# Linear attention with depthwise convolution, then a gated selective-scan block

A Trainium2 kernel in raw Bass, and a series of changes to it. Each change is traced through the code, then its result is given.

The kernel takes eight images of 128 channels by 16x16 pixels through group norm, rotary linear attention with a depthwise 5x5 convolution, and then a gated state-space scan with its own norms and projections. Each engine runs its own program, cut into chains named `weights`, `front`, `mid`, `tail` and `back`, whose `yield` numbers place steps within a period; `unit` steps handle the eight scan groups. SyncE moves most constants in, routes copies through DRAM scratch into `V4`, `XN4`, `Bs` and `Cs`, and copies `parts` straight into `R`. TensorE writes PSUM tensors `F0` to `F3`, `Y`, `D` and `DU`, ScalarE and VectorE turn them into SBUF tensors, many of them in two copies indexed by `j`, and GpSimd works on SBUF tensors alone. Dependencies between engines, and between dependent steps of one engine, are carried by counted semaphores such as `v_shifted`, `f3_read` or `xk_ready`.

## The kernel

This version passes the check below. Parts that the changes do not touch are left out, as marked.

~~~python
from contextlib import ExitStack
import concourse.bass as bass
from concourse import mybir
F32 = mybir.dt.float32
BF16 = mybir.dt.bfloat16
ALU = mybir.AluOpType
ACT = mybir.ActivationFunctionType
AX_X = mybir.AxisListType.X
P = 128
B, C, H, W = 8, 128, 16, 16
T = H * W
HEADS, HD = 8, 16
Q, CM = 4, 32
DI, DS, DCONV, DTR = 64, 16, 4, 2
GROUPS, DD = 8, 8
KS, PAD = 5, 2
WP = W + 2 * PAD
PATCH = ((0, 0), (0, 1), (0, 3), (1, 3))
PLACES = ((0, 0), (0, 1), (1, -1), (1, 1), (2, 0), (3, -1), (3, 1), (4, 0))
ROUNDS = len(PLACES)
SHIFTS = [y * WP + x for y, x in PATCH]
GN_EPS = LN_EPS = 1e-5
NPARTS = 3
def columns(widths):
    at, out = 0, {}
    for name, width in widths:
        out[name] = (at, width)
        at += width
    return out, at
W0, W0_COLS = columns([("wqkvo", 4 * C), ("bqkvo", 4), ("wlepe", Q * ROUNDS), ("blepe", 1), ("wproj", C),
                       ("bproj", 1), ("cos", T), ("sin", T)])
W1, W1_COLS = columns([("lnw", 1), ("lnb", 1), ("wxp", DI), ("wz", DI), ("convw", DI), ("convb", 1),
                       ("wBC", 2 * 2 * DS), ("wdt_in", P), ("wdt_out", P), ("bdt", 1), ("alog", GROUPS), ("D", 1),
                       ("wout", 2 * P), ("pw", C), ("pb", 1), ("skip", 1)])
CC, CC_COLS = columns([("group", P), ("ident", P), ("head", P), ("headq", P), ("rot", P), ("groupsum", P), ("center", P),
                       ("mean", P), ("half", P), ("eps", 1), ("zeps", 1), ("pick", 4 * P), ("place", P),
                       ("ident32", CM)])
def block_kernel(nc, x, w0, w1, cc, out):
    with ExitStack() as ctx:
        def sb(name, shape, dt=F32):
            return ctx.enter_context(nc.sbuf_tensor(name, shape, dt))
        sems = {}
        def S(name):
            if name not in sems:
                sems[name] = ctx.enter_context(nc.semaphore(name))
            return sems[name]
        X = sb("X", [P, B, T])
# ... lines 48 to 50 left out
                                    (("gavg", 2), ("gnv", 1), ("gln", 1), ("grs", 1), ("gsq", 1)))
        wpatch = sb("wpatch", [P, Q * ROUNDS, CM])
        wtap = sb("wtap", [P, DI])
        wdt = sb("wdt", [P, P])
        negA0, negA = sb("negA0", [P, GROUPS]), sb("negA", [P, GROUPS])
        bout = sb("bout", [P, 1])
        dsel = sb("dsel", [P, 4, CM])
        pick = sb("pick", [P, 4, P], BF16)
        xg0, e_qk, r_qk = sb("xg0", [P, T]), sb("e_qk", [P, 2, T]), sb("r_qk", [P, 2, T])
        QK, kraw = sb("QK", [P, 2, T]), sb("kraw", [P, T])
        qsum, Mq, nmx, Ex, sumE, rE, ksum, Mk = (sb(n, [P, w]) for n, w in (
            ("qsum", 1), ("Mq", P), ("nmx", 1), ("Ex", T), ("sumE", 1), ("rE", 1), ("ksum", 1), ("Mk", P)))
        vS, oS = sb("vS", [P, T]), [sb(f"oS_{j}", [P, T]) for j in range(2)]
# ... lines 64 to 66 left out
        QKR = [sb(f"QKR_{j}", [P, 2, T]) for j in range(2)]
        lz, zS = sb("lz", [P, T]), [sb(f"zS_{j}", [P, T]) for j in range(2)]
        KVT, KVM = sb("KVT", [P, 4, P]), [sb(f"KVM_{j}", [P, P]) for j in range(2)]
# ... lines 70 to 73 left out
        XN = [sb(f"XN_{j}", [P, DCONV - 1 + T]) for j in range(2)]
# ... lines 75 to 79 left out
        Z = sb("Z", [P, 2, 2 * T])
        parts = [sb(f"part{i}", [P, 2, 2 * T], BF16) for i in range(NPARTS)]
        R = [sb(f"R_{j}", [NPARTS * 32, 2, 2, 2, 2 * T], BF16) for j in range(2)]
        bc = sb("bc", [2 * 2 * DS, 2 * T])
        Bs = [sb(f"Bs_{j}", [P, 2, 2 * T]) for j in range(2)]
        Cs = [sb(f"Cs_{j}", [P, 2, 2 * T]) for j in range(2)]
        dec = [sb(f"dec_{j}", [P, 4, T]) for j in range(4)]
        bin_ = [sb(f"bin_{j}", [P, 4 * T]) for j in range(2)]
        hst = [sb(f"hst_{j}", [P, 4 * T]) for j in range(4)]
        y2, y3 = sb("y2", [P, 2, T]), sb("y3", [P, T])
        sq2, lr2, rr2, xl2 = (sb(n, [P, T]) for n in ("sq2", "lr2", "rr2", "xl2"))
        F0, F1, F2, F3, Y, D = (ctx.enter_context(nc.psum_tensor(n, [P, 512], F32))
                                for n in ("F0", "F1", "F2", "F3", "Y", "D"))
        DU = ctx.enter_context(nc.psum_tensor("DU", [P, 2, 512], F32))
        def flat(ap):
            return ap.rearrange("p a t -> p (a t)")
        def wt(name, i=0, n=None, rows=P):
            for tile, table in ((W0s, W0), (W1s, W1), (CCs, CC)):
                if name in table:
                    a, w = table[name]
                    n = w if n is None else n
                    return tile[0:rows, a + i:a + i + n]
        def wait(eng, name, count):
            if not isinstance(count, int) or count > 0:
                eng.wait_ge(S(name), count)
        def begin(chain, b, j, at=0):
            steps = chain(b, j)
            return [steps, at + next(steps, IDLE), at]
        def segment(works, s):
            for work in works:
                while work[1] == s:
                    work[1] = work[2] + next(work[0], IDLE)
        def periods(eng, chains, start, unit, finish):
            weights, front, mid, tail, back = chains
            def run(works, last):
                for s in range(last):
                    segment(works, s)
            def period(b, j, ahead=3, behind=True):
                works = []
                if behind:
# ... lines 120 to 141 left out
        SIDES = 4
        SEGMENTS = SIDES * GROUPS
        IDLE = 100 * SEGMENTS
        PROLOGUE = ((0, 36, 67), (37, 66), (66,), (2,))
        LAG = 1
        LEAD = 2
        v_dram = nc.dram_tensor("v_scratch", [P, WP * WP + SHIFTS[-1]], F32).ap()
        xn_dram = nc.dram_tensor("xn_scratch", [P, DCONV - 1 + T], F32).ap()
        bc_dram = nc.dram_tensor("bc_scratch", [2, DS, 2 * 2 * T], F32).ap()
        x_dram = x.rearrange("b c h w -> c b (h w)")
        out_dram = out.rearrange("b c h w -> c b (h w)")
        block = ctx.enter_context(nc.Block())
        @block.sync
        def _(sp):
            sp.dma_start(X[:, 0:1, :], x_dram[:, 0:1, :]).then_inc(S("x0_loaded"), 16)
            sp.dma_start(CCs[:, 0:P], cc[:, 0:P]).then_inc(S("group_loaded"), 16)
            cc_split = CC["pick"][0]
            sp.dma_start(CCs[:, P:cc_split], cc[:, P:cc_split]).then_inc(S("cc_loaded"), 16)
            sp.dma_start(X[:, 1:, :], x_dram[:, 1:, :]).then_inc(S("x_loaded"), 16)
            sp.dma_start(CCs[:, cc_split:], cc[:, cc_split:]).then_inc(S("w1_loaded"), 16)
            sp.dma_start(W1s[:], w1).then_inc(S("w1_loaded"), 16)
            def front(b, j):
                yield 5
                sp.wait_ge(S("vpad_ready"), b + 1)
                sp.dma_start(v_dram, vpad[:]).then_inc(S("v_out"), 16)
                yield 22
                sp.wait_ge(S("v_out"), 16 * (b + 1))
                for n, off in enumerate(SHIFTS):
                    sp.dma_start(V4[CM * n:CM * n + CM, :, :],
                                 v_dram[:, off:off + WP * WP].rearrange("(q c) n -> c q n", q=Q)).then_inc(
                                     S("v_shifted"), 16)
            def mid(b, j):
                yield 23
                sp.wait_ge(S("xn_ready"), b + 1)
                sp.dma_start(xn_dram, XN[j][:]).then_inc(S("xn_out"), 16)
                yield 31
                sp.wait_ge(S("xn_out"), 16 * (b + 1))
                for k in range(DCONV):
                    sp.dma_start(XN4[CM * k:CM * k + CM, :, :],
                                 xn_dram[:, k:k + T].rearrange("(q c) t -> c q t", q=Q)).then_inc(S("xn_shifted"), 16)
            def tail(b, j):
                yield 5
                sp.wait_ge(S("bc_ready"), b + 1)
                sp.dma_start(bc_dram.rearrange("w s (h n) -> h (w s) n", h=2), bc[:]).then_inc(S("bc_out"), 16)
                yield 11
                sp.wait_ge(S("bc_out"), 16 * (b + 1))
                for which, copies in enumerate((Bs[j], Cs[j])):
                    sp.dma_start(flat(copies[:]), bc_dram[which].unsqueeze(0).broadcast_to(
                        [DD, DS, 2 * 2 * T])).then_inc(S("bc_copied"), 16)
                for i in range(NPARTS):
                    yield (14, 20, 21)[i]
                    sp.wait_ge(S(f"part{i}_ready"), b + 1)
                    for half in range(2):
                        for kg in range(2):
                            p0 = 64 * half + 32 * kg
                            sp.dma_start(R[j][32 * i:32 * i + 32, kg, :, half, :],
                                         parts[i][p0:p0 + 32, :, :]).then_inc(S("regrouped"), 16)
            def back(b, j):
                yield 29
                sp.wait_ge(S("f3_read"), b + 2)
                sp.dma_start(out_dram[:, bass.ds(b, 1), :], X[:, bass.ds(b, 1), :]).then_inc(S("stored"), 16)
            def unit(b, j, g, side, more):
                for _ in range(SIDES):
                    side()
            def weights(b, j):
                yield from ()
            periods(sp, (weights, front, mid, tail, back), lambda: None, unit, lambda: None)
            sp.wait_ge(S("stored"), 16 * B)
        @block.tensor
        def _(pe):
            mm = nc.tensor.matmul
            def setup():
                pe.wait_ge(S("group_loaded"), 16)
                averages(0, 0, 1, F0)
                pe.wait_ge(S("cc_loaded"), 16)
                pe.wait_ge(S("wqkvo_loaded"), 16)
            def averages(k, lo, hi, bank):
                pe.wait_ge(S("gin_ready"), k + 1)
                mm(bank[:, 0:2 * (hi - lo)], wt("group"), gin[:, lo:hi, :].rearrange("p b s -> p (b s)"),
                   start=True, stop=True).then_inc(S("gavg_done"), 1)
            def weights(b, j):
                yield 0
                averages(1, 1, B, F3)
                yield 0
                pe.wait_ge(S("gavg_ready"), 2)
                pe.wait_ge(S("w0_loaded"), 16)
                pe.wait_ge(S("w1_loaded"), 32)
                mm(F3[:, 0:P], wt("wdt_in", rows=DTR), wt("wdt_out", rows=DTR), start=True, stop=True)
                mm(F3[:, P:P + 1], wt("pw"), wt("lnb"), start=True, stop=True).then_inc(S("wprod_done"), 1)
            def front(b, j):
                yield 3
                pe.wait_ge(S("xg0_ready"), b + 1)
                wait(pe, "kvm_ready", b)
                for i in range(2):
                    last = mm(F0[:, T * i:T * i + T], wt("wqkvo", C * i, C), xg0[:], start=True, stop=True)
                last.then_inc(S("qk_done"), 1)
                yield 7
                pe.wait_ge(S("qk_act"), 2 * b + 2)
                for i in range(2):
                    last = mm(F0[:, T * i:T * i + T], wt("wqkvo", C * (2 + i), C), xg0[:], start=True, stop=True)
                last.then_inc(S("vo_done"), 1)
                yield 12
                pe.wait_ge(S("k_ready"), b + 1)
                pe.wait_ge(S("mq_ready"), b + 1)
                pe.wait_ge(S("o_ready"), b + 1)
                mm(F0[:, 0:T], Mq[:], kraw[:], start=True, stop=True).then_inc(S("eff_done"), 1)
                yield 20
                pe.wait_ge(S("kk_ready"), b + 1)
                mm(F0[:], wt("rot"), flat(QK[:]), start=True, stop=True).then_inc(S("rot_done"), 1)
                yield 24
                pe.wait_ge(S("mk_ready"), b + 1)
                pe.wait_ge(S("t2_ready"), b + 1)
                mm(F0[:, 0:T], Mk[:], QK[:, 0, :], start=True, stop=True).then_inc(S("den_done"), 1)
                yield 28
                pe.wait_ge(S("rope_ready"), b + 1)
                pe.wait_ge(S("lz_ready"), b + 1)
                for blk in range(2):
                    nc.tensor.transpose(F0[:, P * blk:P * blk + P], QKR[j][:, 1, P * blk:P * blk + P], wt("ident"))
                    last = nc.tensor.transpose(F0[:, 2 * P + P * blk:3 * P + P * blk], vS[:, P * blk:P * blk + P],
                                               wt("ident"))
                last.then_inc(S("kvT_done"), 1)
                yield 30
                pe.wait_ge(S("kvT_ready"), b + 1)
                for blk in range(2):
                    last = mm(F0[:, 0:P], KVT[:, blk, :], KVT[:, 2 + blk, :], start=(blk == 0), stop=(blk == 1))
                last.then_inc(S("kv_done"), 1)
            def mid(b, j):
                for n, (dy, dx) in enumerate(PLACES):
                    yield (0, 0, 0, 3, 3, 3, 4, 4)[n]
                    if n == 0:
                        pe.wait_ge(S("weights_ready"), 1)
                        pe.wait_ge(S("v_shifted"), 16 * len(SHIFTS) * (b + 1))
                        wait(pe, "xl_ready", b)
                    at = dy * WP + dx
                    for q in range(Q):
                        img = V4[:, q, at:at + H * WP].rearrange("p (h w) -> p h w", h=H)
                        last = mm(F1[CM * q:CM * q + CM, 0:T], wpatch[:, ROUNDS * q + n, :],
                                  img[:, :, 0:W],
                                  start=(n == 0), stop=(n == ROUNDS - 1))
                last.then_inc(S("lepe_done"), 1)
                yield 5
                pe.wait_ge(S("kvm_ready"), b + 1)
                pe.wait_ge(S("rope_ready"), b + 1)
                mm(F1[:, T:2 * T], KVM[j][:], QKR[j][:, 0, :], start=True, stop=True).then_inc(S("res_done"), 1)
                yield 7
                pe.wait_ge(S("u3_ready"), b + 1)
                mm(F1[:, 0:T], wt("wproj"), u3[:], start=True, stop=True).then_inc(S("proj_done"), 1)
                yield 13
                pe.wait_ge(S("gi_ready"), b + 1)
                mm(F1[:, T:T + 2], wt("groupsum"), gi[:], start=True, stop=True).then_inc(S("g2_done"), 1)
                yield 19
                pe.wait_ge(S("xg_ready"), b + 1)
                mm(F1[:, 0:T], wt("center"), xg[:], start=True, stop=True).then_inc(S("xc_done"), 1)
                yield 20
                pe.wait_ge(S("sq_ready"), b + 1)
                mm(F1[:, T:2 * T], wt("mean"), sq[:], start=True, stop=True).then_inc(S("var_done"), 1)
            def quarters(half):
                return XN4[:].rearrange("p (a h) t -> p a h t", h=2)[:, :, half, :]
            def tail(b, j):
                yield 5
                pe.wait_ge(S("xn_shifted"), 16 * DCONV * (b + 1))
                wait(pe, "bc_ready", b)
                for half in range(2):
                    last = mm(F2[DI * half:DI * half + DI, :], wtap[:], quarters(half), start=True, stop=True)
                last.then_inc(S("xp_done"), 1)
                yield 6
                pe.wait_ge(S("xs_ready"), b + 1)
                for kg in range(2):
                    for i in range(Q):
                        half, qq = divmod(i, 2)
                        last = mm(F2[CM * i:CM * i + CM, T * kg:T * kg + T], wt("wz", CM * kg, CM),
                                  XN4[:, 2 * qq + half, :], start=True, stop=True)
                last.then_inc(S("z_done"), 1)
                yield 7
                pe.wait_ge(S("f3_read"), 1)
                pe.wait_ge(S("zs_ready"), b + 1)
                mm(F2[:], wdt[:], flat(xs[j][:]), start=True, stop=True).then_inc(S("dt_done"), 1)
                yield 8
                pe.wait_ge(S("abs_ready"), b + 1)
                mm(F2[0:2 * 2 * DS, :], wt("wBC"), flat(xs[j][:]), start=True, stop=True).then_inc(S("bc_done"), 1)
            def back(b, j):
                yield 8
                pe.wait_ge(S("y2_ready"), b + 1)
                pe.wait_ge(S("f3_read"), b + 1)
                for qq in range(2):
                    last = mm(F3[:, 0:T], wt("wout", P * qq, P), y2[:, qq, :], start=(qq == 0), stop=(qq == 1))
                last.then_inc(S("wout_done"), 1)
                yield 12
                pe.wait_ge(S("y3_ready"), b + 1)
                mm(F3[:, 0:T], wt("center"), y3[:], start=True, stop=True).then_inc(S("xc2_done"), 1)
                yield 16
                pe.wait_ge(S("sq2_ready"), b + 1)
                mm(F3[:, T:2 * T], wt("mean"), sq2[:], start=True, stop=True).then_inc(S("var2_done"), 1)
                yield 24
                pe.wait_ge(S("xl2_ready"), b + 1)
                mm(F3[:, 0:T], wt("pw"), xl2[:], start=True, stop=True).then_inc(S("proj2_done"), 1)
            def broadcast_delta(u, j, g, half):
                wait(pe, "decay_ready", 2 * u + half)
                mm(D[:], pick[0:NPARTS * 32, g % 4, :], R[j][:, g // 4, 0, half, :],
                   start=True, stop=True).then_inc(S("delta_bc"), 1)
            def broadcast_du(u, j, g):
                wait(pe, "b_ready", u)
                for half in range(2):
                    last = mm(DU[:, half, :], pick[0:NPARTS * 32, g % 4, :], R[j][:, g // 4, 1, half, :],
                              start=True, stop=True)
                last.then_inc(S("du_bc"), 1)
            def collect(b, j, g):
                pe.wait_ge(S("hc_ready"), GROUPS * b + g + 1)
                if g == 0:
                    wait(pe, "y2_ready", b)
                kg = g // 4
                if g % 4 == 0:
# ... lines 354 to 387 left out
            def finish():
                for g in range(GROUPS - LAG, GROUPS):
                    collect(B - 1, 1, g)
# ... lines 391 to 393 left out
        def _(act):
            af = nc.scalar.activation
            w0_split = W0["wlepe"][0]
            act.dma_start(W0s[:, 0:w0_split], w0[:, 0:w0_split]).then_inc(S("wqkvo_loaded"), 16)
            act.dma_start(W0s[:, w0_split:], w0[:, w0_split:]).then_inc(S("w0_loaded"), 16)
            def setup():
                nc.scalar.preload_act_table_set("natural_log_exp_and_others")
                act.wait_ge(S("cc_loaded"), 16)
                deviations(0, 0, 1)
                act.wait_ge(S("wqkvo_loaded"), 16)
                act.wait_ge(S("vpad_zero"), 1)
                act.wait_ge(S("borders_zero"), 6)
            def deviations(k, lo, hi):
                act.wait_ge(S("gnv_ready"), k + 1)
                af(gln[:, lo:hi, :], gnv[:, lo:hi, :], ACT.Ln, bias=wt("eps"), scale=-1.0).then_inc(S("gln_ready"), 1)
                act.wait_ge(S("gln_ready"), k + 1)
                af(grs[:, lo:hi, :], gln[:, lo:hi, :], ACT.Exp, scale=-0.5).then_inc(S("grs_ready"), 1)
            def front(b, j):
                yield 4
                act.wait_ge(S("qk_done"), b + 1)
                for i in range(2):
                    bias, src = wt("bqkvo", i, 1), F0[:, T * i:T * i + T]
                    af(e_qk[:, i, :], src, ACT.Exp, bias=bias)
                    af(r_qk[:, i, :], src, ACT.Relu, bias=bias).then_inc(S("qk_act"), 1)
                yield 10
                act.wait_ge(S("q_ready"), b + 1)
                af(Mq[:], wt("headq"), ACT.Copy, scale=qsum[:]).then_inc(S("mq_ready"), 1)
                yield 10
                act.wait_ge(S("vo_done"), b + 1)
                wait(act, "lepe_done", b)
                af(vpad[:, 0:WP * WP].rearrange("p (h w) -> p h w", h=WP)[:, PAD:PAD + H, PAD:PAD + W],
                   F0[:, 0:T].rearrange("p (h w) -> p h w", h=H),
                   ACT.Identity, bias=wt("bqkvo", 2, 1)).then_inc(S("vpad_ready"), 1)
                yield 10
                af(vS[:], F0[:, 0:T], ACT.Identity, bias=wt("bqkvo", 2, 1))
                yield 10
                wait(act, "u3_ready", b - 1)
                af(oS[j][:], F0[:, T:2 * T], ACT.Identity, bias=wt("bqkvo", 3, 1)).then_inc(S("o_ready"), 1)
                yield 16
                act.wait_ge(S("nmx_ready"), b + 1)
                af(Ex[:], F0[:, 0:T], ACT.Exp, bias=nmx[:], accum_out=sumE[:]).then_inc(S("exp_eff"), 1)
                yield 18
                act.wait_ge(S("kk_ready"), b + 1)
                af(Mk[:], wt("head"), ACT.Copy, scale=ksum[:]).then_inc(S("mk_ready"), 1)
                yield 24
                act.wait_ge(S("den_done"), b + 1)
                wait(act, "u1_ready", b - 1)
                af(lz[:], F0[:, 0:T], ACT.Ln, bias=wt("zeps")).then_inc(S("lz_ready"), 1)
                yield 29
                act.wait_ge(S("lz_ready"), b + 1)
                af(zS[j][:], lz[:], ACT.Exp, scale=-1.0).then_inc(S("zS_ready"), 1)
                yield 29
                act.wait_ge(S("kvT_done"), b + 1)
                nc.scalar.copy(flat(KVT[:]), F0[:]).then_inc(S("kvT_ready"), 1)
            def mid(b, j):
                yield 13
                act.wait_ge(S("x1_ready"), b + 1)
                af(x1sq[:].unsqueeze(1), X[:, bass.ds(b, 1), :], ACT.Square, accum_out=gi[:, 1:2]).then_inc(
                    S("gi_ready"), 1)
                yield 17
                act.wait_ge(S("nv_ready"), b + 1)
                af(lnv[:], nv[:], ACT.Ln, bias=wt("eps"), scale=-1.0).then_inc(S("lnv_ready"), 1)
                yield 17
                act.wait_ge(S("lnv_ready"), b + 1)
                af(rs[:], lnv[:], ACT.Exp, scale=-0.5).then_inc(S("rs_ready"), 1)
                yield 18
                act.wait_ge(S("xc_done"), b + 1)
                af(sq[:], F1[:, 0:T], ACT.Square).then_inc(S("sq_ready"), 1)
                yield 21
                act.wait_ge(S("var_done"), b + 1)
                af(lr[:], F1[:, T:2 * T], ACT.Ln, bias=wt("eps")).then_inc(S("lr_ready"), 1)
                yield 23
                act.wait_ge(S("lr_ready"), b + 1)
                af(rr[:], lr[:], ACT.Exp, scale=-0.5).then_inc(S("rr_ready"), 1)
                yield 31
                act.wait_ge(S("xl_ready"), b + 1)
                wait(act, "z_done", b)
                wait(act, "xk_ready", b - 1)
                af(XN[j][:, DCONV - 1:], xl[:], ACT.Identity, bias=wt("lnb")).then_inc(S("xn_ready"), 1)
            def tail(b, j):
# ... lines 474 to 482 left out
                act.wait_ge(S("dt_done"), b + 1)
                wait(act, "delta_ready", b)
                af(rl[:], F2[:], ACT.Relu, bias=wt("bdt"))
                af(ab[:], F2[:], ACT.Abs, bias=wt("bdt")).then_inc(S("abs_ready"), 1)
                yield 7
                act.wait_ge(S("abs_ready"), b + 1)
                af(em[:], ab[:], ACT.Exp, scale=-1.0).then_inc(S("em_ready"), 1)
                yield 8
                act.wait_ge(S("em_ready"), b + 1)
                wait(act, "cor_ready", b)
                af(um1[:], em[:], ACT.Identity, bias=1.0).then_inc(S("um1_ready"), 1)
                yield 8
                af(lnu[:], em[:], ACT.Ln, bias=1.0).then_inc(S("lnu_ready"), 1)
                yield 9
                act.wait_ge(S("bc_done"), b + 1)
                wait(act, "bc_copied", 16 * 2 * b)
                wait(act, "hc_ready", GROUPS * (b - 1))
                nc.scalar.copy(bc[:], F2[0:2 * 2 * DS, :]).then_inc(S("bc_ready"), 1)
                yield 12
                act.wait_ge(S("z_delta"), b + 1)
                wait(act, "regrouped", 16 * 4 * NPARTS * b)
                nc.scalar.copy(parts[0][:], Z[:]).then_inc(S("part0_ready"), 1)
                yield 15
                act.wait_ge(S("rem_ready"), b + 1)
                nc.scalar.copy(parts[1][:], Z[:]).then_inc(S("part1_ready"), 1)
                yield 31
                wait(act, "y3_ready", b - 1)
                af(xk[j][:], XN[j][:, DCONV - 1:], ACT.Copy, scale=wt("skip")).then_inc(S("xk_ready"), 1)
            def back(b, j):
                yield 14
                act.wait_ge(S("xc2_done"), b + 1)
                af(sq2[:], F3[:, 0:T], ACT.Square).then_inc(S("sq2_ready"), 1)
                yield 17
                act.wait_ge(S("var2_done"), b + 1)
                af(lr2[:], F3[:, T:2 * T], ACT.Ln, bias=wt("eps")).then_inc(S("lr2_ready"), 1)
                yield 21
                act.wait_ge(S("lr2_ready"), b + 1)
                af(rr2[:], lr2[:], ACT.Exp, scale=-0.5).then_inc(S("rr2_ready"), 1)
            def decay(u, g, half):
                if half == 0:
                    wait(act, "h_ready", u - 3)
                act.wait_ge(S("delta_bc"), 2 * u + half + 1)
                af(dec[g % 4][:, 2 * half:2 * half + 2, 1:T], D[:].rearrange("p (q t) -> p q t", q=2)[:, :, 1:T],
                   ACT.Exp, scale=negA[:, g:g + 1]).then_inc(S("decay_ready"), 1)
# ... lines 527 to 548 left out
        def _(pool):
            tt = nc.gpsimd.tensor_tensor
            nc.gpsimd.memset(vpad[:], 0.0).then_inc(S("vpad_zero"), 1)
            for j in range(2):
                nc.gpsimd.memset(XN[j][:, 0:DCONV - 1], 0.0).then_inc(S("borders_zero"), 1)
            for tile in dec:
                nc.gpsimd.memset(tile[:, :, 0:1], 0.0).then_inc(S("borders_zero"), 1)
            pool.wait_ge(S("w0_loaded"), 16)
            def front(b, j):
                yield 19
                pool.wait_ge(S("kk_ready"), b + 1)
                tt(t1[:], QK[:], wt("cos").unsqueeze(1).broadcast_to([P, 2, T]), ALU.mult).then_inc(S("t1_ready"), 1)
                yield 25
                pool.wait_ge(S("t1_ready"), b + 1)
                pool.wait_ge(S("t2_ready"), b + 1)
                wait(pool, "res_done", b - 1)
                tt(QKR[j][:], t1[:], t2[:], ALU.add).then_inc(S("rope_ready"), 1)
            def mid(b, j):
                yield 4
                pool.wait_ge(S("u2_ready"), b + 1)
                pool.wait_ge(S("o_ready"), b + 1)
                tt(u3[:], u2[:], oS[j][:], ALU.mult).then_inc(S("u3_ready"), 1)
            def tail(b, j):
                yield 15
                pool.wait_ge(S("part0_ready"), b + 1)
                tt(Z[:], Z[:], parts[0][:], ALU.subtract).then_inc(S("rem_ready"), 1)
                yield 17
                pool.wait_ge(S("rem_ready"), b + 1)
                pool.wait_ge(S("part1_ready"), b + 1)
                tt(parts[2][:], Z[:], parts[1][:], ALU.subtract).then_inc(S("part2_ready"), 1)
            def back(b, j):
                yield from ()
            def unit(b, j, g, side, more):
                side()
                side()
                u = GROUPS * b + g
                pool.wait_ge(S("h_ready"), u + 1)
                if g == 0:
                    pool.wait_ge(S("bc_copied"), 16 * 2 * (b + 1))
                tt(hst[g % 4][:], hst[g % 4][:], flat(Cs[j][:]), ALU.mult).then_inc(S("hc_ready"), 1)
                side()
                side()
            def weights(b, j):
                yield from ()
            periods(pool, (weights, front, mid, tail, back), lambda: None, unit, lambda: None)
        @block.vector
        def _(dve):
            v = nc.vector
            def setup():
                statistics(0, 0, 1, F0)
                dve.wait_ge(S("cc_loaded"), 16)
                dve.wait_ge(S("borders_zero"), 6)
            def statistics(k, lo, hi, bank):
# ... lines 602 to 608 left out
                means = gmv[:, lo:hi, 0:1]
                v.tensor_tensor(gsq[:, lo:hi, :], means, means, ALU.mult).then_inc(S("gsq_ready"), 1)
                v.tensor_copy(gin[:, lo:hi, 0:1], means)
                dve.wait_ge(S("gsq_ready"), 2 * k + 1)
                v.tensor_tensor(gin[:, lo:hi, 1:2], gsq[:, lo:hi, :], gmv[:, lo:hi, 1:2], ALU.add).then_inc(
                    S("gin_ready"), 1)
                dve.wait_ge(S("gavg_done"), k + 1)
# ... lines 616 to 618 left out
                averages = gavg[:, lo:hi, 0:1]
                v.tensor_tensor(gsq[:, lo:hi, :], averages, averages, ALU.mult).then_inc(S("gsq_ready"), 1)
                dve.wait_ge(S("gsq_ready"), 2 * k + 2)
                v.tensor_tensor(gnv[:, lo:hi, :], gsq[:, lo:hi, :], gavg[:, lo:hi, 1:2], ALU.subtract).then_inc(
                    S("gnv_ready"), 1)
            def weights(b, j):
# ... lines 625 to 627 left out
                dve.wait_ge(S("w0_loaded"), 16)
                dve.wait_ge(S("w1_loaded"), 32)
                v.tensor_tensor(wpatch[:], wt("ident32").unsqueeze(1).broadcast_to([P, Q * ROUNDS, CM]),
                                wt("wlepe").unsqueeze(2).broadcast_to([P, Q * ROUNDS, CM]), ALU.mult)
                yield 0
                v.tensor_tensor(wtap[:], wt("wxp"), wt("convw"), ALU.mult)
                v.tensor_scalar(dsel[:].rearrange("p a m -> p (a m)"), wt("ident"), wt("D"), None, ALU.mult)
                yield 0
                v.tensor_copy(pick[:].rearrange("p a m -> p (a m)"), wt("pick")).then_inc(S("weights_ready"), 1)
                yield 0
                dve.wait_ge(S("wprod_done"), 1)
                v.tensor_tensor(wdt[:], F3[:, 0:P], wt("half"), ALU.mult)
                v.tensor_tensor(bout[:], F3[:, P:P + 1], wt("pb"), ALU.add).then_inc(S("f3_read"), 1)
                yield 0
                dve.wait_ge(S("expA"), 1)
                v.tensor_scalar(negA[:], negA0[:], -1.0, None, ALU.mult).then_inc(S("negA_ready"), 1)
            def front(b, j):
                yield 3
                dve.wait_ge(S("grs_ready"), 1 if isinstance(b, int) and b == 0 else 2)
                wait(dve, "vo_done", b)
                v.tensor_scalar(xg0[:].unsqueeze(1), X[:, bass.ds(b, 1), :], gavg[:, bass.ds(b, 1), 0:1],
                                grs[:, bass.ds(b, 1), :], ALU.subtract, ALU.mult).then_inc(S("xg0_ready"), 1)
                yield 4
                dve.wait_ge(S("qk_act"), 2 * b + 2)
                v.scalar_tensor_tensor(out=QK[:, 0, :], in0=e_qk[:, 0, :], scalar=1.0, in1=r_qk[:, 0, :],
                                       op0=ALU.min, op1=ALU.add, accum_out=qsum[:]).then_inc(S("q_ready"), 1)
                yield 6
                v.scalar_tensor_tensor(out=kraw[:], in0=e_qk[:, 1, :], scalar=1.0, in1=r_qk[:, 1, :],
                                       op0=ALU.min, op1=ALU.add).then_inc(S("k_ready"), 1)
                yield 15
                dve.wait_ge(S("eff_done"), b + 1)
                v.tensor_reduce(nmx[:], F0[:, 0:T], AX_X, ALU.max, negate=True).then_inc(S("nmx_ready"), 1)
                yield 19
                dve.wait_ge(S("exp_eff"), b + 1)
                v.reciprocal(rE[:], sumE[:]).then_inc(S("rE_ready"), 1)
                yield 19
                dve.wait_ge(S("rE_ready"), b + 1)
                dve.wait_ge(S("k_ready"), b + 1)
                v.scalar_tensor_tensor(out=QK[:, 1, :], in0=Ex[:], scalar=rE[:], in1=kraw[:],
                                       op0=ALU.mult, op1=ALU.mult, accum_out=ksum[:]).then_inc(S("kk_ready"), 1)
                yield 22
                dve.wait_ge(S("w0_loaded"), 16)
                dve.wait_ge(S("rot_done"), b + 1)
                v.tensor_tensor(t2[:], F0[:].rearrange("p (a t) -> p a t", a=2),
                                wt("sin").unsqueeze(1).broadcast_to([P, 2, T]), ALU.mult).then_inc(S("t2_ready"), 1)
                yield 31
                dve.wait_ge(S("kv_done"), b + 1)
                wait(dve, "res_done", b - 1)
                v.tensor_tensor(KVM[j][:], F0[:, 0:P], wt("head"), ALU.mult).then_inc(S("kvm_ready"), 1)
            def mid(b, j):
                yield 7
                dve.wait_ge(S("res_done"), b + 1)
                dve.wait_ge(S("zS_ready"), b + 1)
                v.tensor_tensor(u1[:], F1[:, T:2 * T], zS[j][:], ALU.mult).then_inc(S("u1_ready"), 1)
                yield 7
                dve.wait_ge(S("lepe_done"), b + 1)
                dve.wait_ge(S("u1_ready"), b + 1)
                v.scalar_tensor_tensor(out=u2[:], in0=F1[:, 0:T], scalar=wt("blepe"), in1=u1[:],
                                       op0=ALU.add, op1=ALU.add).then_inc(S("u2_ready"), 1)
                yield 9
                dve.wait_ge(S("proj_done"), b + 1)
                xb = X[:, bass.ds(b, 1), :]
                v.scalar_tensor_tensor(out=xb, in0=F1[:, 0:T].unsqueeze(1), scalar=wt("bproj"), in1=xb,
                                       op0=ALU.add, op1=ALU.add, accum_out=gi[:, 0:1]).then_inc(S("x1_ready"), 1)
                yield 15
                dve.wait_ge(S("g2_done"), b + 1)
                v.tensor_copy(ga[:], F1[:, T:T + 2]).then_inc(S("ga_ready"), 1)
                yield 17
                dve.wait_ge(S("ga_ready"), b + 1)
                v.scalar_tensor_tensor(out=nv[:], in0=ga[:, 0:1], scalar=ga[:, 0:1], in1=ga[:, 1:2],
                                       op0=ALU.mult, op1=ALU.subtract).then_inc(S("nv_ready"), 1)
                yield 19
                dve.wait_ge(S("rs_ready"), b + 1)
                wait(dve, "xc_done", b)
                v.tensor_scalar(xg[:].unsqueeze(1), X[:, bass.ds(b, 1), :], ga[:, 0:1], rs[:], ALU.subtract,
                                ALU.mult).then_inc(S("xg_ready"), 1)
                yield 24
                dve.wait_ge(S("rr_ready"), b + 1)
                v.scalar_tensor_tensor(out=xl[:], in0=F1[:, 0:T], scalar=wt("lnw"), in1=rr[:],
                                       op0=ALU.mult, op1=ALU.mult).then_inc(S("xl_ready"), 1)
            def tail(b, j):
                yield 10
# ... lines 710 to 717 left out
                dve.wait_ge(S("dl1_ready"), b + 1)
                wait(dve, "part2_ready", b)
                v.tensor_tensor(Z[:, 0, :], dl1[:], rl[:], ALU.add).then_inc(S("delta_ready"), 1)
                yield 13
                dve.wait_ge(S("delta_ready"), b + 1)
                v.tensor_tensor(Z[:, 1, :], Z[:, 0, :], flat(xs[j][:]), ALU.mult).then_inc(S("z_delta"), 1)
            def back(b, j):
                yield 4
                dve.wait_ge(S("y_summed"), GROUPS * (b + 1))
                v.tensor_tensor(flat(y2[:]), Y[:], flat(zs[j][:]), ALU.mult).then_inc(S("y2_ready"), 1)
                yield 11
                dve.wait_ge(S("wout_done"), b + 1)
                dve.wait_ge(S("xk_ready"), b + 1)
                v.tensor_tensor(y3[:], xk[j][:], F3[:, 0:T], ALU.add).then_inc(S("y3_ready"), 1)
                yield 23
                dve.wait_ge(S("rr2_ready"), b + 1)
                v.scalar_tensor_tensor(out=xl2[:], in0=F3[:, 0:T], scalar=wt("lnw"), in1=rr2[:],
                                       op0=ALU.mult, op1=ALU.mult).then_inc(S("xl2_ready"), 1)
                yield 27
                dve.wait_ge(S("proj2_done"), b + 1)
                xb = X[:, bass.ds(b, 1), :]
                v.scalar_tensor_tensor(out=xb, in0=F3[:, 0:T].unsqueeze(1), scalar=bout[:], in1=xb,
                                       op0=ALU.add, op1=ALU.add).then_inc(S("f3_read"), 1)
            def times_b(b, u, j, g):
                dve.wait_ge(S("du_bc"), u + 1)
                if g == 0:
                    dve.wait_ge(S("bc_copied"), 16 * 2 * (b + 1))
                wait(dve, "h_ready", u - 1)
                v.tensor_tensor(bin_[g % 2][:], flat(DU[:]), flat(Bs[j][:]), ALU.mult).then_inc(S("b_ready"), 1)
            def unit(b, j, g, side, more):
                u = GROUPS * b + g
# ... lines 749 to 755 left out
                dve.wait_ge(S("decay_ready"), 2 * u + 2)
                wait(dve, "y_summed", u - 3)
                v.tensor_tensor_scan(hst[g % 4][:], flat(dec[g % 4][:]), bin_[g % 2][:], 0.0,
                                     ALU.mult, ALU.add).then_inc(S("h_ready"), 1)
                side()
                side()
            setup()
            periods(dve, (weights, front, mid, tail, back), lambda: times_b(0, 0, 0, 0), unit, lambda: None)
def kernel(**inputs):
# ... lines 765 to 769 left out
    def pack(table, cols, named):
        out = np.zeros((P, cols), f)
        for name, block in named.items():
            start, width = table[name]
            out[:block.shape[0], start:start + width] = block.reshape(block.shape[0], width)
        return out
    def col(v):
        return v.reshape(-1, 1)
    wlepe = np.zeros((len(PATCH), CM, Q, ROUNDS), f)
    placed = set()
    for n, (py, px) in enumerate(PLACES):
        for k, (y, x) in enumerate(PATCH):
            tap = (py + y, px + x)
            if tap not in placed and 0 <= min(tap) and max(tap) < KS:
                placed.add(tap)
                wlepe[k, :, :, n] = a["L0_conv_w_lepe"][:, 0, tap[0], tap[1]].reshape(Q, CM).T
    wlepe = wlepe.reshape(P, Q * ROUNDS)
    w0 = pack(W0, W0_COLS, {
        "wqkvo": a["L0_conv_w_qkvo"].T, "bqkvo": a["L0_conv_b_qkvo"].reshape(4, C).T,
        "wlepe": wlepe, "blepe": col(a["L0_conv_b_lepe"]),
        "wproj": a["L0_conv_w_proj"].T, "bproj": col(a["L0_conv_b_proj"]),
        "cos": np.tile(a["L0_conv_cos"].T, (HEADS, 1)), "sin": np.tile(a["L0_conv_sin"].T, (HEADS, 1))})
    W_in, W_x, W_out = a["L1_conv_W_in"], a["L1_conv_W_x"], a["L1_conv_W_out"]
    wout = np.zeros((P, 2, P), f)
    wz = np.zeros((DCONV, CM, DI), f)
    wz[DCONV - 1] = W_in[DI:].T
    for kg in range(2):
        for q in range(Q):
            i = 2 * (q % 2) + q // 2
            wout[CM * i:CM * i + CM, kg, CM * q:CM * q + CM] = W_out[:, CM * kg:CM * kg + CM].T
    wbc = np.zeros((2, DI, 2, 2 * DS), f)
    for half in range(2):
        wbc[half, :, half] = W_x[DTR:].T
    wbc = wbc.reshape(P, 2 * 2 * DS)
    both = lambda v: np.concatenate([v, v], 0)
    w1 = pack(W1, W1_COLS, {
        "lnw": col(a["L1_conv_norm_w"]), "lnb": col(a["L1_conv_norm_b"]), "wxp": np.tile(W_in[:DI].T, (DCONV, 1)), "wz": wz.reshape(P, DI),
# ... lines 807 to 834 left out
    for name, v in (("x", a["x"]), ("w0", w0), ("w1", w1), ("cc", cc)):
        arrays[name] = np.ascontiguousarray(v)
        args.append(nc.dram_tensor(name, v.shape, mybir.dt.from_np(v.dtype), kind="ExternalInput").ap())
    out = nc.dram_tensor("out", (B, C, H, W), F32, kind="ExternalOutput").ap()
# ... lines 839 to 842 left out
~~~

## The check

Each version is built for the chip and then run in the instruction-level simulator with its race detector on. The run must end, and the outputs must be finite and agree with the reference within bounds. A version can fail by a data race (a PSUM bank conflict among them), a semaphore race, a deadlock, NaN or inf, wrong values, a read of memory that it has not written, or a refusal by the build. The simulator fills memory that was never written with NaN and refuses most reads of bytes that still belong to an earlier tile.

## Change 1, to the kernel above

~~~diff
--- before.py
+++ after.py
@@ -15,10 +15,8 @@
 GROUPS, DD = 8, 8
 KS, PAD = 5, 2
 WP = W + 2 * PAD
-PATCH = ((0, 0), (0, 1), (0, 3), (1, 3))
-PLACES = ((0, 0), (0, 1), (1, -1), (1, 1), (2, 0), (3, -1), (3, 1), (4, 0))
-ROUNDS = len(PLACES)
-SHIFTS = [y * WP + x for y, x in PATCH]
+ROUNDS = 9
+SHIFTS = (0, 1, WP, WP + 1)
 GN_EPS = LN_EPS = 1e-5
 NPARTS = 3
 def columns(widths):
@@ -32,8 +30,8 @@
 W1, W1_COLS = columns([("lnw", 1), ("lnb", 1), ("wxp", DI), ("wz", DI), ("convw", DI), ("convb", 1),
                        ("wBC", 2 * 2 * DS), ("wdt_in", P), ("wdt_out", P), ("bdt", 1), ("alog", GROUPS), ("D", 1),
                        ("wout", 2 * P), ("pw", C), ("pb", 1), ("skip", 1)])
-CC, CC_COLS = columns([("group", P), ("ident", P), ("head", P), ("headq", P), ("rot", P), ("groupsum", P), ("center", P),
-                       ("mean", P), ("half", P), ("eps", 1), ("zeps", 1), ("pick", 4 * P), ("place", P),
+CC, CC_COLS = columns([("group", P), ("eps", 1), ("ident", P), ("head", P), ("headq", P), ("rot", P), ("groupsum", P), ("center", P),
+                       ("mean", P), ("half", P), ("zeps", 1), ("pick", 4 * P), ("place", P),
                        ("ident32", CM)])
 def block_kernel(nc, x, w0, w1, cc, out):
     with ExitStack() as ctx:
@@ -54,6 +52,7 @@
         wdt = sb("wdt", [P, P])
         negA0, negA = sb("negA0", [P, GROUPS]), sb("negA", [P, GROUPS])
         bout = sb("bout", [P, 1])
+        cwout = sb("cwout", [P, 2, P])
         dsel = sb("dsel", [P, 4, CM])
         pick = sb("pick", [P, 4, P], BF16)
         xg0, e_qk, r_qk = sb("xg0", [P, T]), sb("e_qk", [P, 2, T]), sb("r_qk", [P, 2, T])
@@ -266,17 +265,17 @@
                     last = mm(F0[:, 0:P], KVT[:, blk, :], KVT[:, 2 + blk, :], start=(blk == 0), stop=(blk == 1))
                 last.then_inc(S("kv_done"), 1)
             def mid(b, j):
-                for n, (dy, dx) in enumerate(PLACES):
-                    yield (0, 0, 0, 3, 3, 3, 4, 4)[n]
+                for n in range(ROUNDS):
+                    yield (0, 0, 0, 3, 3, 3, 4, 4, 5)[n]
                     if n == 0:
                         pe.wait_ge(S("weights_ready"), 1)
                         pe.wait_ge(S("v_shifted"), 16 * len(SHIFTS) * (b + 1))
                         wait(pe, "xl_ready", b)
-                    at = dy * WP + dx
+                    at = 2 * (n // 3) * WP + 2 * (n % 3)
                     for q in range(Q):
-                        img = V4[:, q, at:at + H * WP].rearrange("p (h w) -> p h w", h=H)
+                        img = V4[:, q, :].rearrange("p (h w) -> p h w", h=WP)
                         last = mm(F1[CM * q:CM * q + CM, 0:T], wpatch[:, ROUNDS * q + n, :],
-                                  img[:, :, 0:W],
+                                  img[:, at // WP:at // WP + H, at % WP:at % WP + W],
                                   start=(n == 0), stop=(n == ROUNDS - 1))
                 last.then_inc(S("lepe_done"), 1)
                 yield 5
@@ -775,14 +774,10 @@
         return out
     def col(v):
         return v.reshape(-1, 1)
-    wlepe = np.zeros((len(PATCH), CM, Q, ROUNDS), f)
-    placed = set()
-    for n, (py, px) in enumerate(PLACES):
-        for k, (y, x) in enumerate(PATCH):
-            tap = (py + y, px + x)
-            if tap not in placed and 0 <= min(tap) and max(tap) < KS:
-                placed.add(tap)
-                wlepe[k, :, :, n] = a["L0_conv_w_lepe"][:, 0, tap[0], tap[1]].reshape(Q, CM).T
+    wlepe = np.zeros((2, 2, CM, Q, 3, 3), f)
+    w5 = np.zeros((C, 6, 6), f)
+    w5[:, :KS, :KS] = a["L0_conv_w_lepe"][:, 0]
+    wlepe[:] = w5.reshape(Q, CM, 3, 2, 3, 2).transpose(3, 5, 1, 0, 2, 4)
     wlepe = wlepe.reshape(P, Q * ROUNDS)
     w0 = pack(W0, W0_COLS, {
         "wqkvo": a["L0_conv_w_qkvo"].T, "bqkvo": a["L0_conv_b_qkvo"].reshape(4, C).T,
~~~

The change computes the depthwise convolution in nine rounds over 2x2 `SHIFTS`, repacks `wlepe`, moves `eps` next to `group` in `CC`, and declares a buffer `cwout`. Two things are to be checked: whether `eps` at its new column has been loaded when `deviations` reads it, and whether the nine windows of `V4` and the rows of `wlepe` together apply each of the 25 taps exactly once.

`columns` gives `group` columns 0 to 127 and `eps` column 128. The transfer into `CCs[:, P:cc_split]` covers 128 to 1153, since nine 128-wide blocks plus `eps` and `zeps` put `pick` at 1154, and it raises `cc_loaded` by 16. ScalarE's `setup` has `act.wait_ge(S("cc_loaded"), 16)` directly before `deviations(0, 0, 1)`, and `wt("eps")` takes its column from the same table. The read of column 128 follows its load.

Round n = 3R + S starts at row 2R and column 2S, so starts are 0, 2 or 4 and windows end by 20 in the 20x20 image. Block 2y + x of `V4` is shifted by 20y + x, and `wlepe` puts tap (2R + y, 2S + x) on that block in column 9q + n. The 36 pairs are distinct: 25 carry the taps and 11 the zeros of row or column 5. A pixel that wraps past column 19 or into the zeroed tail of `vpad` meets only those zeros. The name `cwout` is new with the diff, so the unchanged lines do not read it.

Verdict: it passes the check.

Result: the version passed the check.

## Change 2, on top of change 1

This one passes the check and is taken as given; a later change starts from it.

~~~diff
--- before.py
+++ after.py
@@ -30,8 +30,8 @@
 W1, W1_COLS = columns([("lnw", 1), ("lnb", 1), ("wxp", DI), ("wz", DI), ("convw", DI), ("convb", 1),
                        ("wBC", 2 * 2 * DS), ("wdt_in", P), ("wdt_out", P), ("bdt", 1), ("alog", GROUPS), ("D", 1),
                        ("wout", 2 * P), ("pw", C), ("pb", 1), ("skip", 1)])
-CC, CC_COLS = columns([("group", P), ("eps", 1), ("ident", P), ("head", P), ("headq", P), ("rot", P), ("groupsum", P), ("center", P),
-                       ("mean", P), ("half", P), ("zeps", 1), ("pick", 4 * P), ("place", P),
+CC, CC_COLS = columns([("group", P), ("ident", P), ("head", P), ("headq", P), ("rot", P), ("groupsum", P), ("center", P),
+                       ("mean", P), ("half", P), ("eps", 1), ("zeps", 1), ("pick", 4 * P), ("place", P),
                        ("ident32", CM)])
 def block_kernel(nc, x, w0, w1, cc, out):
     with ExitStack() as ctx:
@@ -52,7 +52,6 @@
         wdt = sb("wdt", [P, P])
         negA0, negA = sb("negA0", [P, GROUPS]), sb("negA", [P, GROUPS])
         bout = sb("bout", [P, 1])
-        cwout = sb("cwout", [P, 2, P])
         dsel = sb("dsel", [P, 4, CM])
         pick = sb("pick", [P, 4, P], BF16)
         xg0, e_qk, r_qk = sb("xg0", [P, T]), sb("e_qk", [P, 2, T]), sb("r_qk", [P, 2, T])
~~~

## Change 3, on top of change 2

~~~diff
--- before.py
+++ after.py
@@ -304,11 +304,8 @@
                 last.then_inc(S("xp_done"), 1)
                 yield 6
                 pe.wait_ge(S("xs_ready"), b + 1)
-                for kg in range(2):
-                    for i in range(Q):
-                        half, qq = divmod(i, 2)
-                        last = mm(F2[CM * i:CM * i + CM, T * kg:T * kg + T], wt("wz", CM * kg, CM),
-                                  XN4[:, 2 * qq + half, :], start=True, stop=True)
+                for half in range(2):
+                    last = mm(F2[DI * half:DI * half + DI, :], wt("wz"), quarters(half), start=True, stop=True)
                 last.then_inc(S("z_done"), 1)
                 yield 7
                 pe.wait_ge(S("f3_read"), 1)
~~~

The change computes the `z` projection with two matmuls, each taking all of `wz` and `quarters(half)`, in place of eight matmuls on 32-column slices of `wz`. Two things are to be checked: whether the rows of `wz` select only the unshifted tap of `XN4`, and whether the partition and column order left in `F2` is the one in which `zs` multiplies `Y` in `back`.

`wz` begins as zeros of shape `(DCONV, CM, DI)` and only `wz[DCONV - 1]` is filled, so rows 96 to 127 carry `W_in[DI:].T`. Those partitions of `XN4` come from `xn_dram[:, k:k + T]` with k = 3, and `XN` stores its sequence from column `DCONV - 1` = 3. The full `wz` therefore selects the unshifted tap, and rows 0 to 95 add zero.

`back` multiplies `Y` by `flat(zs[j][:])` element by element, and `wout` fixes the order of the result. With `i = 2 * (q % 2) + q // 2`, partition block 2 * half + qq and column block kg must hold channels from 32 * kg of quarter 2 * qq + half. The eight removed matmuls wrote exactly that.

The two new ones put channel 32 * kg + m at partition 64 * half + 32 * kg + m, while `quarters(half)` lays quarter 2 * qq + half in column block qq. So kg and qq have changed places. Partitions 32 to 63, columns 0 to 255 need channels 0 to 31 of quarter 2 and receive channels 32 to 63 of quarter 0. Four of eight blocks gate `Y` with the wrong values.

Verdict: it gives wrong values.

Result: the version gave wrong values.

~~~text
output 0 (8, 128, 16, 16): relative error 1.982e-01 (under 2e-2 is asked for); farthest at (6, 74, 5, 4): -0.9867256283760071 for 0.3757592439651489
~~~

## Change 4, to the kernel above

~~~diff
--- before.py
+++ after.py
@@ -32,8 +32,8 @@
 W1, W1_COLS = columns([("lnw", 1), ("lnb", 1), ("wxp", DI), ("wz", DI), ("convw", DI), ("convb", 1),
                        ("wBC", 2 * 2 * DS), ("wdt_in", P), ("wdt_out", P), ("bdt", 1), ("alog", GROUPS), ("D", 1),
                        ("wout", 2 * P), ("pw", C), ("pb", 1), ("skip", 1)])
-CC, CC_COLS = columns([("group", P), ("ident", P), ("head", P), ("headq", P), ("rot", P), ("groupsum", P), ("center", P),
-                       ("mean", P), ("half", P), ("eps", 1), ("zeps", 1), ("pick", 4 * P), ("place", P),
+CC, CC_COLS = columns([("group", P), ("eps", 1), ("ident", P), ("head", P), ("headq", P), ("rot", P), ("groupsum", P), ("center", P),
+                       ("mean", P), ("half", P), ("zeps", 1), ("pick", 4 * P), ("place", P),
                        ("ident32", CM)])
 def block_kernel(nc, x, w0, w1, cc, out):
     with ExitStack() as ctx:
@@ -54,6 +54,7 @@
         wdt = sb("wdt", [P, P])
         negA0, negA = sb("negA0", [P, GROUPS]), sb("negA", [P, GROUPS])
         bout = sb("bout", [P, 1])
+        cwout = sb("cwout", [P, 2, P])
         dsel = sb("dsel", [P, 4, CM])
         pick = sb("pick", [P, 4, P], BF16)
         xg0, e_qk, r_qk = sb("xg0", [P, T]), sb("e_qk", [P, 2, T]), sb("r_qk", [P, 2, T])
@@ -227,7 +228,10 @@
                 pe.wait_ge(S("w0_loaded"), 16)
                 pe.wait_ge(S("w1_loaded"), 32)
                 mm(F3[:, 0:P], wt("wdt_in", rows=DTR), wt("wdt_out", rows=DTR), start=True, stop=True)
-                mm(F3[:, P:P + 1], wt("pw"), wt("lnb"), start=True, stop=True).then_inc(S("wprod_done"), 1)
+                mm(F3[:, P:P + 1], wt("pw"), wt("lnb"), start=True, stop=True)
+                for kg in range(2):
+                    last = mm(F3[:, T + P * kg:T + P * kg + P], wt("wout", P * kg, P), wt("center"), start=True, stop=True)
+                last.then_inc(S("wprod_done"), 1)
             def front(b, j):
                 yield 3
                 pe.wait_ge(S("xg0_ready"), b + 1)
@@ -322,13 +326,11 @@
             def back(b, j):
                 yield 8
                 pe.wait_ge(S("y2_ready"), b + 1)
+                pe.wait_ge(S("xk_ready"), b + 1)
                 pe.wait_ge(S("f3_read"), b + 1)
-                for qq in range(2):
-                    last = mm(F3[:, 0:T], wt("wout", P * qq, P), y2[:, qq, :], start=(qq == 0), stop=(qq == 1))
-                last.then_inc(S("wout_done"), 1)
-                yield 12
-                pe.wait_ge(S("y3_ready"), b + 1)
-                mm(F3[:, 0:T], wt("center"), y3[:], start=True, stop=True).then_inc(S("xc2_done"), 1)
+                for kg in range(2):
+                    mm(F3[:, 0:T], cwout[:, kg, :], y2[:, kg, :], start=(kg == 0), stop=False)
+                mm(F3[:, 0:T], wt("center"), xk[j][:], start=False, stop=True).then_inc(S("xc2_done"), 1)
                 yield 16
                 pe.wait_ge(S("sq2_ready"), b + 1)
                 mm(F3[:, T:2 * T], wt("mean"), sq2[:], start=True, stop=True).then_inc(S("var2_done"), 1)
@@ -398,8 +400,9 @@
             act.dma_start(W0s[:, w0_split:], w0[:, w0_split:]).then_inc(S("w0_loaded"), 16)
             def setup():
                 nc.scalar.preload_act_table_set("natural_log_exp_and_others")
+                act.wait_ge(S("group_loaded"), 16)
+                deviations(0, 0, 1)
                 act.wait_ge(S("cc_loaded"), 16)
-                deviations(0, 0, 1)
                 act.wait_ge(S("wqkvo_loaded"), 16)
                 act.wait_ge(S("vpad_zero"), 1)
                 act.wait_ge(S("borders_zero"), 6)
@@ -506,7 +509,7 @@
                 act.wait_ge(S("rem_ready"), b + 1)
                 nc.scalar.copy(parts[1][:], Z[:]).then_inc(S("part1_ready"), 1)
                 yield 31
-                wait(act, "y3_ready", b - 1)
+                wait(act, "xc2_done", b - 1)
                 af(xk[j][:], XN[j][:, DCONV - 1:], ACT.Copy, scale=wt("skip")).then_inc(S("xk_ready"), 1)
             def back(b, j):
                 yield 14
@@ -637,6 +640,7 @@
                 yield 0
                 dve.wait_ge(S("wprod_done"), 1)
                 v.tensor_tensor(wdt[:], F3[:, 0:P], wt("half"), ALU.mult)
+                v.tensor_copy(flat(cwout[:]), F3[:, T:2 * T])
                 v.tensor_tensor(bout[:], F3[:, P:P + 1], wt("pb"), ALU.add).then_inc(S("f3_read"), 1)
                 yield 0
                 dve.wait_ge(S("expA"), 1)
@@ -725,10 +729,6 @@
                 yield 4
                 dve.wait_ge(S("y_summed"), GROUPS * (b + 1))
                 v.tensor_tensor(flat(y2[:]), Y[:], flat(zs[j][:]), ALU.mult).then_inc(S("y2_ready"), 1)
-                yield 11
-                dve.wait_ge(S("wout_done"), b + 1)
-                dve.wait_ge(S("xk_ready"), b + 1)
-                v.tensor_tensor(y3[:], xk[j][:], F3[:, 0:T], ALU.add).then_inc(S("y3_ready"), 1)
                 yield 23
                 dve.wait_ge(S("rr2_ready"), b + 1)
                 v.scalar_tensor_tensor(out=xl2[:], in0=F3[:, 0:T], scalar=wt("lnw"), in1=rr2[:],
@@ -796,7 +796,7 @@
     for kg in range(2):
         for q in range(Q):
             i = 2 * (q % 2) + q // 2
-            wout[CM * i:CM * i + CM, kg, CM * q:CM * q + CM] = W_out[:, CM * kg:CM * kg + CM].T
+            wout[CM * q:CM * q + CM, kg, CM * i:CM * i + CM] = W_out[:, CM * kg:CM * kg + CM]
     wbc = np.zeros((2, DI, 2, 2 * DS), f)
     for half in range(2):
         wbc[half, :, half] = W_x[DTR:].T
~~~

The change folds `center` into the output projection through a precomputed `cwout`, drops the `y3` step, moves `eps` next to `group`, and has ScalarE run `deviations` after `group_loaded`. Two things are to be checked: whether the transfer that raises `group_loaded` covers the column of `eps`, and whether the three matmuls into `F3` before `xc2_done` accumulate the centred sum of projection and `xk`.

`eps` now has column 128, just past `group`. The transfer that raises `group_loaded` is still `sp.dma_start(CCs[:, 0:P], cc[:, 0:P])`, columns 0 to 127. Column 128 is the first of `CCs[:, P:cc_split]`, which raises `cc_loaded`.

ScalarE's `setup` now waits for `group_loaded` and enters `deviations(0, 0, 1)` ahead of its `cc_loaded` wait. There the `ACT.Ln` with `bias=wt("eps")` waits only for `gnv_ready`. VectorE raises that in `statistics(0, 0, 1, F0)`, and TensorE supplies it from `averages(0, 0, 1, F0)`; both calls precede their own engine's `cc_loaded` wait. The Trainium skill, "DMA: Bandwidth & Descriptors", states that only the full semaphore count shows that all of a transfer's data has landed, and the count of the earlier transfer on SP shows nothing of this later one. The read of `CCs` races its load, on a chip as well.

In `F3` the group starts at kg = 0, adds `cwout` for kg = 1 and `center` with `xk[j]`, all with `start=False` after the first, and raises `xc2_done` on the third. That place holds, but the race comes first, during setup.

Verdict: it fails with a data race.

Result: the version failed with a data race.

~~~text
RaceCondition: Single-core race (core 0)
READ(CCs) without proper synchronization with prior op WRITE(CCs) that updates cc_loaded to 16, but this READ only waited on cc_loaded >= 0. The prior op is SDMA packets on HWDGE queue of SP (qSPDynamicHW) engines 0,1,2,3,4,5,6,7,8,9,10,11,12,13,14,15 (#2 on engine 0).
Prior Instruction I-54 :  SP DMACopy out=[dt.float32@CCs_set+128:[[1826, 128], [1, 1026]]] in=[dt.float32@cc_set+128:[[1826, 128], [1, 1026]]] queue=qSPDynamicHW mode=Copy oob_is_err=True cce_op=AluOpType.bypass single_packet=False ant_dge_precooked=True  update:S[cc_loaded]+=16
Current Instruction I-1718 : ACT Activation wait:S[gnv_ready]>=1 out=[dt.float32@gln_set:[[8, 128], [1, 1]]] in=[dt.float32@gnv_set:[[8, 128], [1, 1]], dt.float32@CCs_set+128:[[1826, 128], [1, 1]], -1, 0] func=ActivationFunctionType.Ln  update:S[gln_ready]++1
~~~

## Change 5, to the kernel above

~~~diff
--- before.py
+++ after.py
@@ -32,8 +32,8 @@
 W1, W1_COLS = columns([("lnw", 1), ("lnb", 1), ("wxp", DI), ("wz", DI), ("convw", DI), ("convb", 1),
                        ("wBC", 2 * 2 * DS), ("wdt_in", P), ("wdt_out", P), ("bdt", 1), ("alog", GROUPS), ("D", 1),
                        ("wout", 2 * P), ("pw", C), ("pb", 1), ("skip", 1)])
-CC, CC_COLS = columns([("group", P), ("ident", P), ("head", P), ("headq", P), ("rot", P), ("groupsum", P), ("center", P),
-                       ("mean", P), ("half", P), ("eps", 1), ("zeps", 1), ("pick", 4 * P), ("place", P),
+CC, CC_COLS = columns([("group", P), ("eps", 1), ("ident", P), ("head", P), ("headq", P), ("rot", P), ("groupsum", P), ("center", P),
+                       ("mean", P), ("half", P), ("zeps", 1), ("pick", 4 * P), ("place", P),
                        ("ident32", CM)])
 def block_kernel(nc, x, w0, w1, cc, out):
     with ExitStack() as ctx:
@@ -54,6 +54,7 @@
         wdt = sb("wdt", [P, P])
         negA0, negA = sb("negA0", [P, GROUPS]), sb("negA", [P, GROUPS])
         bout = sb("bout", [P, 1])
+        cwout = sb("cwout", [P, 2, P])
         dsel = sb("dsel", [P, 4, CM])
         pick = sb("pick", [P, 4, P], BF16)
         xg0, e_qk, r_qk = sb("xg0", [P, T]), sb("e_qk", [P, 2, T]), sb("r_qk", [P, 2, T])
@@ -86,7 +87,7 @@
         dec = [sb(f"dec_{j}", [P, 4, T]) for j in range(4)]
         bin_ = [sb(f"bin_{j}", [P, 4 * T]) for j in range(2)]
         hst = [sb(f"hst_{j}", [P, 4 * T]) for j in range(4)]
-        y2, y3 = sb("y2", [P, 2, T]), sb("y3", [P, T])
+        y2 = sb("y2", [P, 2, T])
         sq2, lr2, rr2, xl2 = (sb(n, [P, T]) for n in ("sq2", "lr2", "rr2", "xl2"))
         F0, F1, F2, F3, Y, D = (ctx.enter_context(nc.psum_tensor(n, [P, 512], F32))
                                 for n in ("F0", "F1", "F2", "F3", "Y", "D"))
@@ -154,9 +155,10 @@
         @block.sync
         def _(sp):
             sp.dma_start(X[:, 0:1, :], x_dram[:, 0:1, :]).then_inc(S("x0_loaded"), 16)
-            sp.dma_start(CCs[:, 0:P], cc[:, 0:P]).then_inc(S("group_loaded"), 16)
+            cc_first = CC["ident"][0]
+            sp.dma_start(CCs[:, 0:cc_first], cc[:, 0:cc_first]).then_inc(S("group_loaded"), 16)
             cc_split = CC["pick"][0]
-            sp.dma_start(CCs[:, P:cc_split], cc[:, P:cc_split]).then_inc(S("cc_loaded"), 16)
+            sp.dma_start(CCs[:, cc_first:cc_split], cc[:, cc_first:cc_split]).then_inc(S("cc_loaded"), 16)
             sp.dma_start(X[:, 1:, :], x_dram[:, 1:, :]).then_inc(S("x_loaded"), 16)
             sp.dma_start(CCs[:, cc_split:], cc[:, cc_split:]).then_inc(S("w1_loaded"), 16)
             sp.dma_start(W1s[:], w1).then_inc(S("w1_loaded"), 16)
@@ -227,7 +229,10 @@
                 pe.wait_ge(S("w0_loaded"), 16)
                 pe.wait_ge(S("w1_loaded"), 32)
                 mm(F3[:, 0:P], wt("wdt_in", rows=DTR), wt("wdt_out", rows=DTR), start=True, stop=True)
-                mm(F3[:, P:P + 1], wt("pw"), wt("lnb"), start=True, stop=True).then_inc(S("wprod_done"), 1)
+                mm(F3[:, P:P + 1], wt("pw"), wt("lnb"), start=True, stop=True)
+                for kg in range(2):
+                    last = mm(F3[:, T + P * kg:T + P * kg + P], wt("wout", P * kg, P), wt("center"), start=True, stop=True)
+                last.then_inc(S("wprod_done"), 1)
             def front(b, j):
                 yield 3
                 pe.wait_ge(S("xg0_ready"), b + 1)
@@ -322,13 +327,11 @@
             def back(b, j):
                 yield 8
                 pe.wait_ge(S("y2_ready"), b + 1)
+                pe.wait_ge(S("xk_ready"), b + 1)
                 pe.wait_ge(S("f3_read"), b + 1)
-                for qq in range(2):
-                    last = mm(F3[:, 0:T], wt("wout", P * qq, P), y2[:, qq, :], start=(qq == 0), stop=(qq == 1))
-                last.then_inc(S("wout_done"), 1)
-                yield 12
-                pe.wait_ge(S("y3_ready"), b + 1)
-                mm(F3[:, 0:T], wt("center"), y3[:], start=True, stop=True).then_inc(S("xc2_done"), 1)
+                for kg in range(2):
+                    mm(F3[:, 0:T], cwout[:, kg, :], y2[:, kg, :], start=(kg == 0), stop=False)
+                mm(F3[:, 0:T], wt("center"), xk[j][:], start=False, stop=True).then_inc(S("xc2_done"), 1)
                 yield 16
                 pe.wait_ge(S("sq2_ready"), b + 1)
                 mm(F3[:, T:2 * T], wt("mean"), sq2[:], start=True, stop=True).then_inc(S("var2_done"), 1)
@@ -398,8 +401,9 @@
             act.dma_start(W0s[:, w0_split:], w0[:, w0_split:]).then_inc(S("w0_loaded"), 16)
             def setup():
                 nc.scalar.preload_act_table_set("natural_log_exp_and_others")
+                act.wait_ge(S("group_loaded"), 16)
+                deviations(0, 0, 1)
                 act.wait_ge(S("cc_loaded"), 16)
-                deviations(0, 0, 1)
                 act.wait_ge(S("wqkvo_loaded"), 16)
                 act.wait_ge(S("vpad_zero"), 1)
                 act.wait_ge(S("borders_zero"), 6)
@@ -506,7 +510,7 @@
                 act.wait_ge(S("rem_ready"), b + 1)
                 nc.scalar.copy(parts[1][:], Z[:]).then_inc(S("part1_ready"), 1)
                 yield 31
-                wait(act, "y3_ready", b - 1)
+                wait(act, "xc2_done", b - 1)
                 af(xk[j][:], XN[j][:, DCONV - 1:], ACT.Copy, scale=wt("skip")).then_inc(S("xk_ready"), 1)
             def back(b, j):
                 yield 14
@@ -637,6 +641,7 @@
                 yield 0
                 dve.wait_ge(S("wprod_done"), 1)
                 v.tensor_tensor(wdt[:], F3[:, 0:P], wt("half"), ALU.mult)
+                v.tensor_copy(flat(cwout[:]), F3[:, T:2 * T])
                 v.tensor_tensor(bout[:], F3[:, P:P + 1], wt("pb"), ALU.add).then_inc(S("f3_read"), 1)
                 yield 0
                 dve.wait_ge(S("expA"), 1)
@@ -725,10 +730,6 @@
                 yield 4
                 dve.wait_ge(S("y_summed"), GROUPS * (b + 1))
                 v.tensor_tensor(flat(y2[:]), Y[:], flat(zs[j][:]), ALU.mult).then_inc(S("y2_ready"), 1)
-                yield 11
-                dve.wait_ge(S("wout_done"), b + 1)
-                dve.wait_ge(S("xk_ready"), b + 1)
-                v.tensor_tensor(y3[:], xk[j][:], F3[:, 0:T], ALU.add).then_inc(S("y3_ready"), 1)
                 yield 23
                 dve.wait_ge(S("rr2_ready"), b + 1)
                 v.scalar_tensor_tensor(out=xl2[:], in0=F3[:, 0:T], scalar=wt("lnw"), in1=rr2[:],
@@ -796,7 +797,7 @@
     for kg in range(2):
         for q in range(Q):
             i = 2 * (q % 2) + q // 2
-            wout[CM * i:CM * i + CM, kg, CM * q:CM * q + CM] = W_out[:, CM * kg:CM * kg + CM].T
+            wout[CM * q:CM * q + CM, kg, CM * i:CM * i + CM] = W_out[:, CM * kg:CM * kg + CM]
     wbc = np.zeros((2, DI, 2, 2 * DS), f)
     for half in range(2):
         wbc[half, :, half] = W_x[DTR:].T
~~~

The change folds `center` into a precomputed `cwout`, removes `y3`, moves `eps` next to `group`, splits the constant load at `cc_first`, and runs `deviations` after `group_loaded`. Two things are to be checked: whether the transposed packing of `wout` makes `cwout` the centred projection that `back` needs, and whether `group_loaded`, `xk_ready` and `xc2_done` order every read and reuse of `eps` and `xk`.

`wout` now holds `W_out[:, CM * kg:CM * kg + CM]` at rows 32q, columns 32i. A matmul gives `lhsT.T @ rhs`, so the setup product with `center` has at row 32i + m the sum over c of `W_out[c, 32kg + m]` times `center` row 32q + c. Used as `lhsT` on `y2[:, kg, :]`, it applies the projection and then `center`. The third matmul adds `center` on `xk[j]`, which completes the centred sum. VectorE copies `cwout` ahead of the instruction that raises `f3_read`; the Trainium skill, "PSUM — Partial Sum Buffer", calls its queue strict FIFO, and `back` waits for `f3_read`.

`cc_first` is 129, so the transfer raising `group_loaded` covers columns 0 to 128, `eps` included, and ScalarE waits for its 16 before `deviations`. Columns 129 to 1153 stay under `cc_loaded`.

For `xk`, ScalarE raises `xk_ready` on the write and TensorE waits for b + 1. `xc2_done` sits on the matmul that reads `xk[j]`; ScalarE's wait for b - 1 means image b - 2, the previous user of that copy, has finished reading it. The `y3_ready` that this wait replaces came after the same `y2_ready`, `f3_read` and `xk_ready` of image b - 2, so it adds no circle. TensorE's own wait for `xk_ready` follows its wait for `y2_ready`, whose scan needs the `parts` written in the same `tail`, and the `xk` step of that `tail` waits for nothing past image b - 2.

Verdict: it passes the check.

Result: the version passed the check.

## Change 6, on top of change 5

~~~diff
--- before.py
+++ after.py
@@ -271,17 +271,17 @@
                     last = mm(F0[:, 0:P], KVT[:, blk, :], KVT[:, 2 + blk, :], start=(blk == 0), stop=(blk == 1))
                 last.then_inc(S("kv_done"), 1)
             def mid(b, j):
-                for n, (dy, dx) in enumerate(PLACES):
-                    yield (0, 0, 0, 3, 3, 3, 4, 4)[n]
+                for n in range(ROUNDS):
+                    yield (0, 0, 0, 3, 3, 3, 4, 4, 5)[n]
                     if n == 0:
                         pe.wait_ge(S("weights_ready"), 1)
                         pe.wait_ge(S("v_shifted"), 16 * len(SHIFTS) * (b + 1))
                         wait(pe, "xl_ready", b)
-                    at = dy * WP + dx
+                    at = 2 * (n // 3) * WP + 2 * (n % 3)
                     for q in range(Q):
-                        img = V4[:, q, at:at + H * WP].rearrange("p (h w) -> p h w", h=H)
+                        img = V4[:, q, :].rearrange("p (h w) -> p h w", h=WP)
                         last = mm(F1[CM * q:CM * q + CM, 0:T], wpatch[:, ROUNDS * q + n, :],
-                                  img[:, :, 0:W],
+                                  img[:, at // WP:at // WP + H, at % WP:at % WP + W],
                                   start=(n == 0), stop=(n == ROUNDS - 1))
                 last.then_inc(S("lepe_done"), 1)
                 yield 5
~~~

The change replaces the `PLACES` loop in TensorE's `mid` with a loop over `ROUNDS` that derives each `V4` window from a 3x3 grid with step two. Two things are to be checked: whether each window stays inside the `WP` by `WP` image in `V4`, and whether the window of round `n` agrees with the taps packed in `wlepe` and the offsets in `SHIFTS`.

`ROUNDS` is still `len(PLACES)`, which is 8, so n runs from 0 to 7 and the window origins are (0,0), (0,2), (0,4), (2,0), (2,2), (2,4), (4,0) and (4,2). SyncE fills each `V4` row with `WP * WP` = 400 values, which `h=WP` splits into 20 by 20. The largest origin is 4 and 4 + 16 = 20, so every window stays inside the image.

`wlepe` is still packed from `PLACES` and `PATCH`, and `SHIFTS` still comes from `PATCH`: offsets 0, 1, 3 and 23. Round n's weights belong to origins (0,0), (0,1), (1,-1), (1,1), (2,0), (3,-1), (3,1) and (4,0). Only n = 0 agrees with the new grid.

In round 1 the packing places tap (0,2) on block 1, since (0,1) plus the patch offset (0,1) is (0,2). The matmul now reads that block at origin (0,2), so it multiplies the pixel at (0,3) by the weight of (0,2). Rounds 2 to 7 are displaced likewise. Every semaphore count is unaltered and the program ends, but `F1` holds a wrong convolution and the output is wrong.

Verdict: it gives wrong values.

Result: the version gave wrong values.

~~~text
output 0 (8, 128, 16, 16): relative error 5.603e-01 (under 2e-2 is asked for); farthest at (5, 76, 5, 5): -2.551874876022339 for 0.9124531149864197
~~~
